# A change to a kernel

A Trainium2 kernel in raw Bass. Each change is traced through the code before it is run; then its result is given, and at the end why.

## The inputs

The reference program's inputs, by name, type and shape:

~~~text
x: float32 [4, 256, 256]
ctx_1024: float32 [4, 256, 128]
fside_BxSx2_0: float32 [4, 256, 2]
g_xattn: float32 [2]
g_ffn: float32 [2]
L0_xattn_in_proj_w: float32 [256, 128]
L0_xattn_conv_w: float32 [256, 1, 4]
L0_xattn_conv_b: float32 [256]
L0_xattn_x_proj_w: float32 [40, 256]
L0_xattn_dt_proj_w: float32 [256, 8]
L0_xattn_dt_proj_b: float32 [256]
L0_xattn_A_log: float32 [256, 16]
L0_xattn_D: float32 [256]
L0_ffn_gate_w: float32 [8, 256]
L0_ffn_gate_proj: float32 [8, 176, 256]
L0_ffn_up_proj: float32 [8, 176, 256]
L0_ffn_down_proj: float32 [8, 256, 176]
L1_xattn_Wq: float32 [256, 256]
L1_xattn_Wkv: float32 [128, 512]
L1_xattn_Wout: float32 [256, 256]
L1_xattn_bout: float32 [256]
L1_ffn_W_gate: float32 [16, 256]
L1_ffn_W_qkv: float32 [768, 256]
~~~

## The kernel

This version passes the check below. Parts that the changes do not touch are left out, as marked.

~~~python
from contextlib import ExitStack
import concourse.bass as bass
from concourse import mybir
F32 = mybir.dt.float32
BF16 = mybir.dt.bfloat16
I32 = mybir.dt.int32
ALU = mybir.AluOpType
ACT = mybir.ActivationFunctionType
AX = mybir.AxisListType
P = 128
B, L, C = 4, 256, 256
T = B * L // P
NT = B * L
CTX = 128
NS, RANK, KCONV = 16, 8, 4
E, FD = 8, 176
NF = E * FD // P
H1, D1 = 32, 8
H2, D2 = 16, 16
EPS = 1e-5
SMALL = 0.05
TWO_PI_HI = 6.28125
TWO_PI_LO = 2.0 * 3.141592653589793 - 6.28125
ROUND = 12582912.0
PI_IN = 3.1415925
RING = 4
UNITS = 2 * B
TURN0 = 14
MAX0 = 18
LAG = 2
def flamingo_program(nc, d, out):
    ctx = ExitStack()
    with ctx:
        def sb(name, shape, dt=F32):
            return ctx.enter_context(nc.sbuf_tensor(name, shape, dt))
        sems = {}
        def S(name):
            if name not in sems:
                sems[name] = ctx.enter_context(nc.semaphore(name))
            return sems[name]
        x = sb("x", [P, T, C])
        xn = sb("xn", [P, T, C])
        xnT = sb("xnT", [P, 2, NT])
        stats = sb("stats", [P, T, 6])
        mv = sb("mv", [P, T, 2])
# ... lines 46 to 65 left out
        tw3 = sb("tw3", [P, T, 96])
        twT = sb("twT", [96, NT], BF16)
        k1T = sb("k1T", [P, 2, NT])
        k2T = sb("k2T", [P, 2, NT])
        vaug = sb("vaug", [P, T, H1, 32])
        cosT = sb("cosT", [P, NT])
        sinT = sb("sinT", [P, NT])
        area = sb("area", [P, 21520])
        used = [0]
        def part(shape, dt=F32, rows=P):
            n = 1
            for s in shape:
                n *= s
            w = n if dt != BF16 else n // 2
            a = area[0:rows, used[0]:used[0] + w]
            used[0] += w
            if dt != F32:
                a = a.bitcast(dt)
            if len(shape) == 2:
                a = a.rearrange("p (a b) -> p a b", a=shape[0])
            elif len(shape) == 3:
                a = a.rearrange("p (a b c) -> p a b c", a=shape[0], b=shape[1])
            return a
        wk1 = part([C]); wk2 = part([C]); wv = part([C]); win = part([C])
        ctxT = part([NT])
        xproj = part([2, 104]); dtw = part([C]); convw = part([2, KCONV]); convb = part([2])
        dtb = part([2]); negA = part([2, NS]); Dp = part([2])
        pos = part([T, 2]); ang = part([T, 8]); rnd = part([T, 8]); trig = part([T, 8])
        ecs = part([2, P], rows=8); csT = part([NT], rows=8)
        sel = part([2 * NS, P], BF16, rows=96)
        dsplit = part([NT], BF16, rows=96)
        zg = part([2, NT]); u = part([2, NT]); dt = part([2, NT]); w = part([2, NT])
        scan0 = used[0]
        xin = part([2, B * (L + 3)]); mid3 = part([NT], rows=P); conv = part([2, NT])
        midb = part([NT], BF16, rows=96); lob = part([NT], BF16, rows=96); hib = part([NT], BF16, rows=96)
        end0 = used[0]
        xp = xin.rearrange("p a (b l) -> p a b l", b=B)
        spare = sb("parts", [P, 3, 2, NT], BF16)
        parts = spare
        second = spare[:, :, :, :].rearrange("p c k t -> p c (k t)").bitcast(F32)
        absx = [xin[:, 0, 0:NT], second[:, 0, :]]
        expx = [conv[:, 0, :], second[:, 1, :]]
        used[0] = scan0
        dA = [part([NT]) for _ in range(2)]
        end0 = max(end0, used[0])
        used[0] = scan0
        dA = [part([NT]) for _ in range(2)]
        Bsb = [area[:, 0:NT], area[:, NT:2 * NT]]
        dBu = part([2, NT]); hst = part([2, NT])
        prod = xn[:, :, :].rearrange("p (a t) c -> p a (t c)", a=2)
        assert max(end0, used[0]) <= 21520, (end0, used[0])
        yT = xnT
        used[0] = 0
        rl = part([T, E]); i1 = part([T, E]); i2 = part([T, E]); tmp8 = part([T, E]); tw = part([T, E])
        m1 = part([T]); m2 = part([T]); mi = part([T]); w1 = part([T]); w2 = part([T]); twb = part([T, E], BF16)
        downT = part([NF, C])
        hid = part([NF, 512])
        free_late = used[0]
        sg = part([2, 512]); h1 = part([2, 512])
        free_sooner = used[0]
        gateT = part([2, E * FD]); upT = part([2, E * FD])
        free_now = used[0]
        used[0] = 0
        Pb = [part([4 * 256]) for _ in range(4)]
        both = used[0]
        PAIR = 2 * 16 * 256 // 2
        slot_at = [21520 - PAIR, 21520 - 2 * PAIR, 21520 - 3 * PAIR, both]
        assert slot_at[0] >= free_now and slot_at[1] >= free_sooner and slot_at[2] >= free_late
        assert both + PAIR <= slot_at[2]
        qs, ks = [], []
        for at in slot_at:
            used[0] = at
            qs.append(part([16, 256], BF16, rows=75))
            ks.append(part([16, 256], BF16, rows=75))
        qs2, qx2 = [], []
        for at in slot_at:
            used[0] = at
            qs2.append(part([H2, 256], BF16))
            qx2.append(part([H2, 256], BF16, rows=19))
        ks2 = tw3[:, :, :].rearrange("p a b -> p (a b)")[:, 0:NT // 2].bitcast(BF16)
        kx2 = twT[0:19, :]
        mx = sb("mx", [P, 2, 2, 16])
# ... lines 148 to 157 left out
        kd = nc.dram_tensor("kd", (H1, 3, 3, D1, NT), BF16, kind="Internal").ap()
        qd = nc.dram_tensor("qd", (H1, 3, D1, NT), BF16, kind="Internal").ap()
        q2d = nc.dram_tensor("q2d", (H2, 3, D2, NT), BF16, kind="Internal").ap()
        gl = sb("gl", [P, T, H2])
        va2 = vaug[:, :, 0, :]
        gi = sb("gi", [P, T, H2]); gm = sb("gm", [P, T]); gt = sb("gt", [P, T, H2]); gs = sb("gs", [P, T])
        kvp = cosT[:, :].rearrange("p (a b) -> p a b", a=2)
        ksv = sb("ksv", [P, T, 2, D2])
        fin = sinT[:, 0:2 * C].rearrange("p (a b) -> p a b", a=2)
        psum = ctx.enter_context(nc.psum_tensor("psum", [P, 8, 512], F32))
        def bank(i, n=1):
            return psum[:, i:i + n, :].rearrange("p a b -> p (a b)")
        dqs = []
        block = ctx.enter_context(nc.Block())
        xt = d["x"].rearrange("b (t p) c -> p (b t) c", p=P)
        ot = out.rearrange("b (t p) c -> p (b t) c", p=P)
        def batch_of(u):
            return 2 * (u // 4) + u % 2
        def half_of(u):
            return u // 2 % 2
        def m_loaded(tag, u):
            return 48 * (u // RING + 1 if tag == "1" else UNITS // RING + 1)
        @block.sync
        def _(sp):
            def load(dst, name, s):
                sp.dma_start(dst, d[name]).then_inc(S(s), 16)
            load(ctxT, "ctxT", "ld_in")
            load(win, "win", "ld_in")
# ... lines 186 to 188 left out
            load(wk2, "wk2", "ld_kv")
            for dst, name in ((convw, "convw"), (convb, "convb"), (xproj, "xproj"), (dtb, "dtb"),
                              (negA, "alog"), (Dp, "dp"), (gates[:, :], "gates"), (ident[:, :], "ident"), (ecs, "ecs"),
                              (sel, "sel"), (consts[:, :], "consts")):
                load(dst, name, "ld_small")
            sp.dma_start(dtw[96:104, :], d["dtw"]).then_inc(S("ld_small"), 16)
            load(wv, "wv", "ld_v")
            for dst, name in ((identb[:, :], "identb"), (maskA[:, :, :], "maskA"),
                              (maskB[:, :, :], "maskB"), (rank8[:, :], "rank8"), (rank16[:, :], "rank16"),
                              (wq1[:, :, :], "wq1"), (wq2[:, :, :], "wq2"), (wout[:, :, :], "wout"),
                              (bout[:, :], "bout"), (wqkv[:, :, :], "wqkv"), (wg16[:, :, :], "wg16"),
                              (wg8[:, :, :], "wg8"), (ex8[:, :, :], "ex8"), (onesr[:, :], "onesr")):
                load(dst, name, "ld_late")
            sp.wait_ge(S("y_gated"), 2)
            for dst, name in ((gateT, "gateT"), (upT, "upT")):
                load(dst, name, "ld_moe")
            load(downT, "downT", "ld_down")
            sp.wait_ge(S("k_parts"), 6)
# ... lines 207 to 212 left out
            def load_k(u):
                k, b = 16 * half_of(u), batch_of(u)
                sp.dma_start(ks[u % RING][0:72, :, :],
                             kd.rearrange("h c a e t -> (c a e) h t")[:, k:k + 16, L * b:L * b + L])\
                  .then_inc(S(f"k_slot{u % RING}"), 16)
            def load_q(u):
                k, b = 16 * half_of(u), batch_of(u)
                for c in range(3):
                    sp.dma_start(qs[u % RING][24 * c:24 * c + 24, :, :],
                                 qd.rearrange("h a e t -> (a e) h t")[:, k:k + 16, L * b:L * b + L])\
                      .then_inc(S(f"q_slot{u % RING}"), 16)
            def first_k(u):
                sp.dma_start(ks[u][72:75, :, :], d["ones3"]).then_inc(S(f"k_slot{u}"), 16)
                load_k(u)
            def store_q(half, k):
                for c in range(3):
                    sp.wait_ge(S(f"q_parts{k}"), 3 * half + c + 1)
                    sp.dma_start(qd[16 * k:16 * k + 16, c, :, 512 * half:512 * half + 512],
                                 parts[:, c, k, 512 * half:512 * half + 512]).then_inc(S("q_stored"), 16)
                sp.wait_ge(S("q_stored"), 48 * (2 * half + k + 1))
            def load_m(u):
                sp.wait_ge(S("m_copied1"), u + 1)
                for c in range(3):
                    sp.dma_start(qs[u % RING][72 + c:73 + c, :, :], mrow[16 * c:16 * c + 16, u % 2, :])\
                      .then_inc(S(f"m_slot{u % RING}"), 16)
# ... lines 238 to 265 left out
            def store_q2(half):
                for k in range(2):
                    for c, name in enumerate(("q2_high", "q2_mid", "q2_low")):
                        sp.wait_ge(S(name), 2 * half + k + 1)
                        sp.dma_start(q2d[8 * k:8 * k + 8, c, :, 512 * half:512 * half + 512],
                                     parts[:, c, k, 512 * half:512 * half + 512]).then_inc(S("q2_stored"), 16)
                sp.wait_ge(S("q2_stored"), 96 * (half + 1))
            def load_q2(b):
                rows_of = q2d.rearrange("h a e t -> (a e) h t")[:, :, L * b:L * b + L]
                for r, n in ((0, 48), (48, 48), (96, 32)):
                    sp.dma_start(qs2[b][r:r + n, :, :], rows_of[0:n]).then_inc(S(f"q_slot{b}"), 16)
                sp.dma_start(qx2[b][0:16, :, :], rows_of[32:48]).then_inc(S(f"q_slot{b}"), 16)
            def load_m2(b):
                sp.wait_ge(S("m_copied2"), b + 1)
                for c in range(3):
                    sp.dma_start(qx2[b][16 + c:17 + c, :, :], mrow[16 * c:16 * c + 16, b % 2, :])\
                      .then_inc(S(f"m_slot{b}"), 16)
# ... lines 283 to 298 left out
        def _(pe):
            def turn_tiles(src_of, at, ready, done):
                for t in range(T):
                    if ready:
                        pe.wait_ge(S(ready), t + 1)
                    for k in range(2):
                        m = pe.transpose(psum[:, at + 2 * k + t // 4, P * (t % 4):P * (t % 4) + P],
                                         src_of(t, k), ident[:, :])
                    m.then_inc(S(done), 1)
            pe.wait_ge(S("ld_in"), 32)
            for k in range(2):
                for c in range(2):
                    m = pe.matmul(bank(2 * k + c), win[:, P * k:P * k + P], ctxT[:, 512 * c:512 * c + 512],
                                  start=True, stop=True)
            m.then_inc(S("inproj"), 1)
            pe.wait_ge(S("ld_kv"), 32)
            for n, wk in enumerate((wk1, wk2)):
                if n:
                    pe.wait_ge(S("xin_copied"), 2)
                for k in range(2):
                    for c in range(2):
                        m = pe.matmul(bank(4 - 4 * n + 2 * k + c), wk[:, P * k:P * k + P],
                                      ctxT[:, 512 * c:512 * c + 512], start=True, stop=True)
                m.then_inc(S("k_proj"), 1)
            pe.wait_ge(S("ld_small"), 16 * 12)
            pe.wait_ge(S("u_ready"), 2)
            pe.wait_ge(S("k1_out"), 2)
            for c in range(2):
                for k in range(2):
                    m = pe.matmul(psum[0:104, 4 + c, :], xproj[:, k, :], u[:, k, 512 * c:512 * c + 512],
                                  start=(k == 0), stop=(k == 1))
            m.then_inc(S("xdbl"), 1)
            pe.wait_ge(S("trig_ready"), 1)
            pe.wait_ge(S("k2_out"), 2)
            for t in range(T):
                m = pe.transpose(psum[0:8, 2 + t // 4, P * (t % 4):P * (t % 4) + P], trig[:, t, :], ident[:, :])
            m.then_inc(S("cs_turned"), 1)
            pe.wait_ge(S("dtlow"), 1)
            for k in range(2):
                for c in range(2):
                    m = pe.matmul(bank((6, 0)[k] + c), dtw[96:104, P * k:P * k + P],
                                  mid3[96:104, 512 * c:512 * c + 512], start=True, stop=True)
                m.then_inc(S("dtpre"), 1)
            def values(t0):
                for t in range(t0, t0 + 4):
                    m = pe.matmul(psum[:, 6 + t // 2 % 2, C * (t % 2):C * (t % 2) + C], ctxT[:, P * t:P * t + P],
                                  wv[:, :], start=True, stop=True)
                m.then_inc(S("v_proj"), 1)
            pe.wait_ge(S("ld_v"), 16)
            pe.wait_ge(S("dtpre_read"), 2)
            values(0)
            pe.wait_ge(S("cs_copied"), 1)
            pe.wait_ge(S("hi_ready"), 1)
            pe.wait_ge(S("split_read"), 1)
            for i in range(2):
                for c in range(2):
                    m = pe.matmul(bank(4 - 2 * i + c), ecs[:, i, :], csT[:, 512 * c:512 * c + 512],
                                  start=True, stop=True)
                m.then_inc(S("cs_spread"), 1)
            units = 2 * NS
            pe.wait_ge(S("split_done"), 1)
            pe.wait_ge(S("dtpre_read"), 4)
            def spread(at, row):
                for c in range(2):
                    m = pe.matmul(bank(at + c), sel[:, row, :], dsplit[:, 512 * c:512 * c + 512],
                                  start=True, stop=True)
                return m
            def add_state(i):
                pe.wait_ge(S("prod_ready"), i + 1)
                if i == 0:
                    pe.wait_ge(S("v_out"), 4)
                if i == NS:
                    pe.wait_ge(S("y_taken"), 1)
                for c in range(2):
                    m = pe.matmul(bank(6 + c), ident[:, :], prod[:, i % 2, 512 * c:512 * c + 512],
                                  start=(i % NS == 0), stop=(i % NS == NS - 1))
                m.then_inc(S("y_sum"), 1)
            def spread_b(i):
                if i >= 2:
                    pe.wait_ge(S("b_copied"), i - 1)
                spread(2 * (i % 2), i % NS).then_inc(S("b_spread"), 1)
            spread_b(0)
            pe.wait_ge(S("v_out"), 2)
            values(4)
            pe.wait_ge(S("cs_out"), 2)
            spread_b(1)
            for i in range(units):
                if i >= 1:
                    pe.wait_ge(S("prod_ready"), i)
                spread(4, NS + i % NS).then_inc(S("c_spread"), 1)
                if i + 2 < units:
                    spread_b(i + 2)
                if i >= 1:
                    add_state(i - 1)
            add_state(units - 1)
            pe.wait_ge(S("b_copied"), units)
            pe.wait_ge(S("y_gated"), 2)
            for t in range(T):
                for k in range(2):
                    m = pe.transpose(psum[:, t // 2, C * (t % 2) + P * k:C * (t % 2) + P * k + P],
                                     yT[:, k, P * t:P * t + P], ident[:, :])
                if t % 2:
                    m.then_inc(S("y_turned"), 1)
            pe.wait_ge(S("ld_late"), 16 * 14)
            pe.wait_ge(S("x1"), 4)
            turn_tiles(lambda t, k: xn[:, t, P * k:P * k + P], 0, "xn1", "n1_turned")
            pe.wait_ge(S("n1_out"), 4)
            for t in range(T):
                for k in range(2):
                    m = pe.matmul(psum[:, 4, E * t:E * t + E], xnT[:, k, P * t:P * t + P], wg8[:, k, :],
                                  start=(k == 0), stop=(k == 1))
            m.then_inc(S("router"), 1)
            pe.wait_ge(S("ld_moe"), 32)
            def weights_of(i):
                c = i // NF
# ... lines 414 to 422 left out
                pe.matmul(bank(3 * (i % 2) + 2), ex8[:, i % NF, :], twT[:, 512 * c:512 * c + 512],
                          start=True, stop=True).then_inc(S("tw_spread"), 1)
            def down(c):
                pe.wait_ge(S("hid_ready"), NF * (c + 1))
# ... lines 427 to 446 left out
            def some_maxima(tag, maxima, s, i, jj, at=0):
                n = 16 * s + 2 * i + jj
                if n >= 2:
                    pe.wait_ge(S("max" + tag), n - 1)
                maxima(s, i, jj, at).then_inc(S("logit" + tag), 1)
            def ready1(u):
                pe.wait_ge(S(f"k_slot{u % RING}"), 16 + 16 * (u // RING + 1))
                pe.wait_ge(S(f"q_slot{u % RING}"), 48 * (u // RING + 1))
            def maxima1(u, i, jj, at):
                qt, g = i // 4, i % 4
                for j in range(2):
                    h = 4 * g + 2 * jj + j
                    m = pe.matmul(psum[:, at + jj, 256 * j:256 * j + 256],
                                  qs[u % RING][0:72, h, P * qt:P * qt + P],
                                  ks[u % RING][0:72, h, :], start=True, stop=True)
                return m
            def turn_m(u, at, tag="1"):
                pe.wait_ge(S("m_parts" + tag), u + 1)
                for qt in range(2):
                    m = pe.transpose(psum[0:48, at, P * qt:P * qt + P], m3[:, u % 2, qt, :], ident[:, :])
                m.then_inc(S("m_turned" + tag), 1)
            def turn_half(half, k, at, ready="xn2", turned="n2_turned"):
                for t in range(4 * half, 4 * half + 4):
                    if k == 0 and ready:
                        pe.wait_ge(S(ready), t + 1)
                    m = pe.transpose(psum[:, at, P * (t % 4):P * (t % 4) + P], xn[:, t, P * k:P * k + P], ident[:, :])
                m.then_inc(S(turned), 1)
            def q_half(half, n, k, at):
                for kk in range(2):
                    m = pe.matmul(bank(at), (wq1, wq2)[n][:, kk, P * k:P * k + P],
                                  xnT[:, kk, 512 * half:512 * half + 512], start=(kk == 0), stop=(kk == 1))
                m.then_inc(S("q_proj"), 1)
            def unit0_maxima(n):
                if n == 0:
                    ready1(0)
                    pe.wait_ge(S("q_out"), 4)
                some_maxima("1", maxima1, 0, n // 2, n % 2, 6)
# ... lines 484 to 520 left out
            def attention(tag, units, first, slots_ready, maxima, probs, values, side):
                for s in range(first, units + LAG + 1):
                    for i in range(8):
# ... lines 524 to 545 left out
                        if i % 2 == 0:
                            G = 4 * u + i // 2 - 1
# ... lines 548 to 572 left out
            def project(half, c, at):
                for t in range(4 * half + 2 * c, 4 * half + 2 * c + 2):
                    dst = psum[:, at, C * (t % 2):C * (t % 2) + C]
                    for k in range(2):
                        pe.matmul(dst, xnT[:, k, P * t:P * t + P], wout[:, k, :], start=(k == 0), stop=False)
                    m = pe.matmul(dst, onesr[:, :], bout[:, :], start=False, stop=True)
                m.then_inc(S("proj1"), 1)
            def gate_logits(half, at):
                for t in range(4 * half, 4 * half + 4):
                    for k in range(2):
                        m = pe.matmul(psum[:, at, H2 * (t % 4):H2 * (t % 4) + H2], xnT[:, k, P * t:P * t + P],
                                      wg16[:, k, :], start=(k == 0), stop=(k == 1))
                m.then_inc(S("gate_logit"), 1)
            def q2_half(half, k, at):
                for kk in range(2):
                    m = pe.matmul(bank(at), wqkv[:, kk, P * k:P * k + P], xnT[:, kk, 512 * half:512 * half + 512],
                                  start=(kk == 0), stop=(kk == 1))
                m.then_inc(S("q2_proj"), 1)
            def keys_values(t, at):
                for kk in range(2):
                    m = pe.matmul(bank(at), xnT[:, kk, P * t:P * t + P], wqkv[:, kk, C:3 * C],
                                  start=(kk == 0), stop=(kk == 1))
                m.then_inc(S("kv_proj"), 1)
            def turn_keys(half, at):
                pe.wait_ge(S("kt_ready"), half + 1)
                for t in range(4):
                    pe.transpose(psum[:, at, P * t:P * t + P], kt[half][:, t, 0:P], ident[:, :])
                    m = pe.transpose(psum[0:19, at + 1, P * t:P * t + P], kt[half][:, t, P:P + 19], ident[:, :])
                m.then_inc(S("ks_turned"), 1)
# ... lines 602 to 646 left out
            def probs1(u, g, kt, at):
                for j in range(4):
                    m = pe.matmul(psum[:, at + j // 2, 256 * (j % 2):256 * (j % 2) + 256],
                                  ks[u % RING][:, 4 * g + j, P * kt:P * kt + P],
                                  qs[u % RING][:, 4 * g + j, :], start=True, stop=True)
                return m
# ... lines 653 to 689 left out
            def ready2(b):
                pe.wait_ge(S("ks_out"), 2 * (b // 2) + 2)
                pe.wait_ge(S(f"q_slot{b}"), 48 * (UNITS // RING) + 64)
# ... lines 693 to 705 left out
            def probs2(b, g, kt, at):
                q0 = P * kt
                n = 256 - q0
                for jj in range(2):
# ... lines 710 to 715 left out
                    m = pe.matmul(o.rearrange("p (j k) -> p j k", j=2)[:, :, 0:P], identb[:, :], maskB[:, :, 0:P],
                                  start=False, stop=True, skip_group_check=True)
                return m
            attention("2", B, 0, ready2, maxima2, probs2, lambda G, kt, j: va2[:, 2 * (G // 4) + kt, :], side2)
        def rotate(eng, step, half, k):
            hs = slice(512 * half, 512 * half + 512)
            q, p2, n = qr[:, k, hs], tmpq_of[half][:, k, :], 4 * half
            def done(ins, c):
                ins.then_inc(S(f"q_parts{k}"), 1)
                eng.wait_ge(S(f"q_parts{k}"), 3 * half + c + 1)
            eng.wait_ge(S("k_stored"), 288)
            eng.wait_ge(S("q_out"), 4 * half + 2 * k + 2)
            step(eng.tensor_tensor(q, q, cosT[:, hs], ALU.mult))
            step(eng.tensor_tensor(p2, p2, sinT[:, hs], ALU.mult))
            step(eng.tensor_tensor(q, q, p2, ALU.add))
            done(eng.tensor_copy(parts[:, 0, k, hs], q), 0)
# ... lines 732 to 736 left out
        def _(act):
            chain = [0]
            def link(ins):
                chain[0] += 1
                ins.then_inc(S("act_chain"), 1)
                act.wait_ge(S("act_chain"), chain[0])
            def rstd_of(n):
                act.wait_ge(S("mv"), n + 1)
                link(act.activation(lnv[:, :], mv[:, :, 1], ACT.Ln, bias=consts[:, 0:1]))
                act.activation(rstd[:, :], lnv[:, :], ACT.Exp, scale=-0.5).then_inc(S("rstd"), 1)
            def rstd_half(half, n=2):
                hs = slice(4 * half, 4 * half + 4)
                act.wait_ge(S(f"mv{n}"), half + 1)
                link(act.activation(lnv[:, hs], mv[:, hs, 1], ACT.Ln, bias=consts[:, 0:1]))
                act.activation(rstd[:, hs], lnv[:, hs], ACT.Exp, scale=-0.5).then_inc(S(f"rstd{n}"), 1)
            def turned_out(half, k, at):
                act.wait_ge(S("n2_turned"), 2 * half + k + 1)
                act.activation(xnT[:, k, 512 * half:512 * half + 512], bank(at), ACT.Copy).then_inc(S("n2_out"), 1)
            def q_out(half, n, k, at):
                act.wait_ge(S("q_proj"), 4 * half + 2 * k + n + 1)
                if half == n == k == 0:
                    act.wait_ge(S("k_parts"), 6)
                dst = tmpq_of[half][:, k, :] if n else qr[:, k, 512 * half:512 * half + 512]
                act.activation(dst, bank(at), ACT.Copy).then_inc(S("q_out"), 1)
            def m_out(u, tag, at):
                act.wait_ge(S("m_turned" + tag), u + 1)
                if u >= 2:
                    act.wait_ge(S(f"m_slot{(u - 2) % RING}"), m_loaded(tag, u - 2))
                act.activation(mrow[:, u % 2, :], psum[0:48, at, 0:256], ACT.Copy).then_inc(S("m_copied" + tag), 1)
            def evacuate(turned, done):
                act.wait_ge(S(turned), 4)
                act.activation(xnT[:, 0, 0:512], bank(0), ACT.Copy).then_inc(S(done), 1)
                act.wait_ge(S(turned), 8)
                act.activation(xnT[:, 0, 512:1024], bank(1), ACT.Copy).then_inc(S(done), 1)
            act.wait_ge(S("inproj"), 1)
            act.wait_ge(S("xin_zero"), 1)
            for k in range(2):
                act.activation(xp[:, k, :, 3:3 + L], bank(2 * k, 2).rearrange("p (b l) -> p b l", b=B),
                               ACT.Copy).then_inc(S("xin_copied"), 1)
            act.wait_ge(S("ld_small"), 16 * 12)
            act.activation(tg[:, :], gates[:, :], ACT.Tanh).then_inc(S("tg"), 1)
# ... lines 778 to 780 left out
            for k in range(2):
                act.activation(k1T[:, k, :], bank(4 + 2 * k, 2), ACT.Copy).then_inc(S("k1_out"), 1)
            for k in range(2):
                act.wait_ge(S("conv_done"), k + 1)
# ... lines 785 to 791 left out
            act.wait_ge(S("xdbl"), 1)
            act.activation(mid3[96:104, :], psum[96:104, 4:6, :].rearrange("p a b -> p (a b)"), ACT.Copy)\
               .then_inc(S("dtlow"), 1)
            act.activation(hib, psum[0:96, 4:6, :].rearrange("p a b -> p (a b)"), ACT.Copy).then_inc(S("hi_ready"), 1)
            for k in range(2):
                act.wait_ge(S("dtpre"), k + 1)
                act.activation(absx[k], bank((6, 0)[k], 2), ACT.Abs, bias=dtb[:, k:k + 1])\
                   .then_inc(S("dtpre_read"), 1)
                act.activation(dt[:, k, :], bank((6, 0)[k], 2), ACT.Relu, bias=dtb[:, k:k + 1])\
                   .then_inc(S("dtpre_read"), 1)
            act.wait_ge(S("dtpre_read"), 3)
            for k in range(2):
                act.activation(expx[k], absx[k], ACT.Exp, scale=-1.0).then_inc(S("exp_ready"), 1)
            act.wait_ge(S("cs_turned"), 1)
            act.activation(csT, psum[0:8, 2:4, :].rearrange("p a b -> p (a b)"), ACT.Copy).then_inc(S("cs_copied"), 1)
            for k in range(2):
                act.wait_ge(S("exp_ready"), k + 1)
                act.activation(w[:, k, :], expx[k], ACT.Ln, bias=consts[:, 1:2]).then_inc(S("ln_ready"), 1)
            def values_out(half):
                act.wait_ge(S("v_proj"), half + 1)
                act.wait_ge(S("vaug_ones"), 1)
                for n in range(2):
                    t = 4 * half + 2 * n
                    act.activation(vaug[:, t:t + 2, :, 0:D1],
                                   bank(6 + n).rearrange("p (t h e) -> p t h e", t=2, h=H1), ACT.Copy)\
                       .then_inc(S("v_out"), 1)
            values_out(0)
            for i, dst in enumerate((cosT, sinT)):
                act.wait_ge(S("cs_spread"), i + 1)
                act.activation(dst[:, :], bank(4 - 2 * i, 2), ACT.Copy).then_inc(S("cs_out"), 1)
            values_out(1)
            for i in range(2 * NS):
                k, n = i // NS, i % NS
                act.wait_ge(S("b_spread"), i + 1)
                if i >= 2:
                    act.wait_ge(S("dBu_ready"), i - 1)
                act.activation(Bsb[i % 2], bank(2 * (i % 2), 2), ACT.Copy).then_inc(S("b_copied"), 1)
                if n == 0:
                    act.wait_ge(S("w_ready"), k + 1)
                if i == 0:
                    act.wait_ge(S("negA"), 1)
                    act.wait_ge(S("dA_zero"), 1)
                if i >= 2:
                    act.wait_ge(S("scanned"), i - 1)
                act.activation(dA[i % 2].rearrange("p (b l) -> p b l", b=B)[:, :, 1:L],
                               dt[:, k, :].rearrange("p (b l) -> p b l", b=B)[:, :, 1:L], ACT.Exp,
                               scale=negA[:, k, n:n + 1]).then_inc(S("dA_ready"), 1)
            rstd_of(1)
            evacuate("n1_turned", "n1_out")
            act.wait_ge(S("m_diff"), 1)
            act.activation(w1, w2, ACT.Exp).then_inc(S("e2"), 1)
            for i in range(2 * NF):
                act.wait_ge(S("gate_up"), 2 * i + 1)
                if i >= 2:
                    act.wait_ge(S("gu_done"), i - 1)
                act.activation(sg[:, i % 2, :], bank(3 * (i % 2)), ACT.Silu).then_inc(S("silu_done"), 1)
                if i == NF + 1:
                    rstd_half(0)
                if i == TURN0:
                    for k in range(2):
                        turned_out(0, k, 6 + k)
                if i in (TURN0 + 1, TURN0 + 2):
                    for n in range(2):
                        q_out(0, n, i - TURN0 - 1, 6 + n)
            m_out(0, "1", 5)
            rstd_half(1)
            def attention(tag, units, first, scale, side):
                for s in range(first, units + LAG + 1):
                    u = s - LAG
                    for i in range(8):
                        if i == 1 and 1 <= s <= units:
                            m_out(s - 1, tag, 7)
                        if 0 <= u < units:
                            n, g, kt = 8 * u + i, 4 * u + i // 2, i % 2
                            act.wait_ge(S("lt" + tag), n + 1)
                            if g >= 2:
                                act.wait_ge(S("o_sum" + tag), g - 1)
                            w2n = 512 - 256 * kt if tag == "2" else 512
                            act.activation(Pb[2 * (g % 2) + kt][:, 0:2 * w2n].rearrange("p (a b) -> p a b", a=2),
                                           psum[:, 2 + 2 * kt:4 + 2 * kt, 0:w2n], ACT.Exp, scale=scale)\
                               .then_inc(S("prob" + tag), 1)
                        G = 4 * u + i // 2 - 1
                        if i % 2 == 0 and 0 <= G < 4 * units:
# ... lines 875 to 877 left out
                            act.activation(osb[:, G // 4 % 2, 256 * (G % 4):256 * (G % 4) + 256], psum[:, 6, 0:256],
                                           ACT.Copy).then_inc(S("o_copied" + tag), 1)
                        side(s, i)
            def side1(s, i):
                job = 8 * (s - LAG) + i - 2
                if 0 <= job < 2:
                    turned_out(1, job, 7)
                if 2 <= job < 6:
                    q_out(1, job % 2, (job - 2) // 2, 7)
                j = 8 * (s - UNITS) + i
                if j == 4:
                    rstd_half(0, 3)
                if j == 8:
                    gate_exp(0)
            def gate_exp(half):
                act.wait_ge(S("gdiff"), half + 1)
                hs = slice(4 * half, 4 * half + 4)
                act.activation(gt[:, hs, :], gt[:, hs, :], ACT.Exp).then_inc(S("gexp"), 1)
            def keys_out(half, at):
                act.wait_ge(S("ks_turned"), half + 1)
                hs = slice(512 * half, 512 * half + 512)
                act.activation(ks2[:, hs], bank(at), ACT.Copy).then_inc(S("ks_out"), 1)
                act.activation(kx2[:, hs], psum[0:19, at + 1, :], ACT.Copy).then_inc(S("ks_out"), 1)
            def half_out(turned, at, done):
                for k in range(2):
                    act.wait_ge(S(turned), k + 3)
                    act.activation(xnT[:, k, 512:1024], bank(at + k), ACT.Copy).then_inc(S(done), 1)
            def side2(s, i):
                j = 8 * s + i
                if j == 4:
                    rstd_half(1, 3)
                if j == 6:
                    half_out("n3_turned", 4, "n3_out1")
                if j == 8:
                    gate_exp(1)
                if j == 15:
                    keys_out(1, 3)
            attention("1", UNITS, LAG, float(D1) ** -0.5, side1)
            keys_out(0, 0)
            half_out("a_turned", 2, "a_out1")
            attention("2", B, 0, float(D2) ** -0.5, side2)
        @block.gpsimd
        def _(pool):
            chain = [0]
            def link(ins):
                chain[0] += 1
                ins.then_inc(S("pool_chain"), 1)
                pool.wait_ge(S("pool_chain"), chain[0])
            pool.memset(vaug[:, :, :, :], 1.0).then_inc(S("vaug_ones"), 1)
            pool.memset(tw3[:, :, :], 0.0).then_inc(S("tw3_zero"), 1)
            for i in range(2 * NS):
                k = i // NS
                if i % NS == 0:
                    pool.wait_ge(S("w_ready"), k + 1)
                pool.wait_ge(S("b_copied"), i + 1)
                if i >= 2:
                    pool.wait_ge(S("scanned"), i - 1)
                pool.tensor_tensor(dBu[:, i % 2, :], w[:, k, :], Bsb[i % 2], ALU.mult).then_inc(S("dBu_ready"), 1)
            pool.wait_ge(S("k1_out"), 2)
            pool.wait_ge(S("k2_out"), 2)
            pool.wait_ge(S("cs_out"), 2)
            for k in range(2):
                link(pool.tensor_tensor(k1T[:, k, :], k1T[:, k, :], cosT[:, :], ALU.mult))
                link(pool.tensor_tensor(k2T[:, k, :], k2T[:, k, :], sinT[:, :], ALU.mult))
            for k in range(2):
                link(pool.tensor_tensor(k1T[:, k, :], k1T[:, k, :], k2T[:, k, :], ALU.add))
                pool.tensor_copy(parts[:, 0, k, :], k1T[:, k, :]).then_inc(S("k_parts"), 1)
                pool.wait_ge(S("k_parts"), 3 * k + 1)
                link(pool.tensor_tensor(k1T[:, k, :], k1T[:, k, :], parts[:, 0, k, :], ALU.subtract))
                pool.tensor_copy(parts[:, 1, k, :], k1T[:, k, :]).then_inc(S("k_parts"), 1)
                pool.wait_ge(S("k_parts"), 3 * k + 2)
                pool.tensor_tensor(parts[:, 2, k, :], k1T[:, k, :], parts[:, 1, k, :], ALU.subtract)\
                    .then_inc(S("k_parts"), 1)
            def maxima_parts(tag, first, last):
                for u in range(first, last):
                    pool.wait_ge(S("max" + tag), 16 * (u + 1))
                    if u >= 2:
                        pool.wait_ge(S("m_turned" + tag), u - 1)
                    o = m3[:, u % 2, :, :]
                    link(pool.tensor_scalar(mr[:, :, :], mx[:, u % 2, :, :], -1.0, 0.0, ALU.mult, ALU.add))
                    link(pool.tensor_copy(mb[:, :, :], mr[:, :, :]))
                    pool.tensor_copy(o[:, :, 0:16], mb[:, :, :])
# ... lines 960 to 974 left out
            def q2_parts(half):
                hs = slice(512 * half, 512 * half + 512)
                for k in range(2):
                    pool.wait_ge(S("q2_read"), 2 * half + k + 1)
                    pool.tensor_copy(parts[:, 1, k, hs], qr[:, k, hs]).then_inc(S("q2_mid"), 1)
                    pool.wait_ge(S("q2_mid"), 2 * half + k + 1)
                    pool.tensor_tensor(parts[:, 2, k, hs], qr[:, k, hs], parts[:, 1, k, hs], ALU.subtract)\
                        .then_inc(S("q2_low"), 1)
# ... lines 983 to 987 left out
        def _(v):
            chain = [0]
            def link(ins):
                chain[0] += 1
                ins.then_inc(S("dve_chain"), 1)
                v.wait_ge(S("dve_chain"), chain[0])
            def norm_stats(n, tiles=range(T), ready=None):
                for t in range(T):
                    if ready:
                        v.wait_ge(S(ready), t // 2 + 1)
                    last = v.bn_stats(stats[:, t, :], x[:, t, :])
                link(last)
                for t in range(T):
                    last = v.bn_aggr(mv[:, t, :], stats[:, t, :])
                last.then_inc(S("mv"), 1)
            def norm_apply(n, name):
                v.wait_ge(S("rstd"), n + 1)
                for t in range(T):
                    v.tensor_scalar(xn[:, t, :], x[:, t, :], mv[:, t, 0:1], rstd[:, t:t + 1],
                                    ALU.subtract, ALU.mult).then_inc(S(name), 1)
            def evacuate(turned, done):
                v.wait_ge(S(turned), 4)
                v.tensor_copy(xnT[:, 1, 0:512], bank(2)).then_inc(S(done), 1)
                v.wait_ge(S(turned), 8)
                v.tensor_copy(xnT[:, 1, 512:1024], bank(3)).then_inc(S(done), 1)
            v.memset(xp[:, :, :, 0:3], 0.0).then_inc(S("xin_zero"), 1)
            v.wait_ge(S("ld_pos"), 16)
# ... lines 1015 to 1019 left out
            for s in range(2):
                c8 = slice(4 * s, 4 * s + 4)
                last = v.tensor_scalar(rnd[:, :, c8], ang[:, :, c8], 1.0 / 6.283185307179586,
                                       0.25 if s == 0 else 0.0, ALU.mult, ALU.add)
            link(last)
            link(v.tensor_scalar(rnd, rnd, ROUND, None, ALU.add))
# ... lines 1026 to 1048 left out
            v.tensor_scalar(negA, negA, -1.0, None, ALU.mult).then_inc(S("negA"), 1)
            v.wait_ge(S("hi_ready"), 1)
            xd = psum[0:96, 4:6, :].rearrange("p a b -> p (a b)")
            rest = mid3[0:96, :]
            v.tensor_tensor(rest, xd, hib, ALU.subtract).then_inc(S("split_read"), 1)
            v.wait_ge(S("split_read"), 1)
            link(v.tensor_copy(midb, rest))
            link(v.tensor_tensor(rest, rest, midb, ALU.subtract))
# ... lines 1057 to 1088 left out
            def take_y(k):
                v.wait_ge(S("y_sum"), NS * (k + 1))
                v.scalar_tensor_tensor(yT[:, k, :], u[:, k, :], Dp[:, k:k + 1], bank(6, 2),
                                       ALU.mult, ALU.add).then_inc(S("y_taken"), 1)
                v.wait_ge(S("y_taken"), k + 1)
                v.tensor_tensor(yT[:, k, :], yT[:, k, :], zg[:, k, :], ALU.mult).then_inc(S("y_gated"), 1)
            for i in range(2 * NS):
                v.wait_ge(S("dA_ready"), i + 1)
                v.wait_ge(S("dBu_ready"), i + 1)
                v.tensor_tensor_scan(hst[:, i % 2, :], dA[i % 2], dBu[:, i % 2, :], 0.0, ALU.mult, ALU.add)\
                 .then_inc(S("scanned"), 1)
# ... lines 1100 to 1111 left out
            def residual(n, turned, banks, gate, name, t0=0):
                for c in range(n):
                    v.wait_ge(S(turned), t0 // 2 + c + 1)
                    xs = x[:, t0 + 2 * c:t0 + 2 * c + 2, :].rearrange("p a b -> p (a b)")
                    v.scalar_tensor_tensor(xs, bank(banks + c), tg[:, gate:gate + 1], xs, ALU.mult, ALU.add)\
                     .then_inc(S(name), 1)
# ... lines 1118 to 1125 left out
            def bc(a, n, tiles=T):
                return a.unsqueeze(2).to_broadcast([P, tiles, n])
            def first_best(val, m, ind, work, best, rank, n, tiles=T):
                link(v.tensor_reduce(m, val, AX.X, ALU.max))
                link(v.tensor_tensor(work, val, bc(m, n, tiles), ALU.is_equal))
                link(v.tensor_tensor(work, work, rank.unsqueeze(1).to_broadcast([P, tiles, n]), ALU.mult))
                link(v.tensor_reduce(best, work, AX.X, ALU.max))
                link(v.tensor_tensor(ind, work, bc(best, n, tiles), ALU.is_equal))
            def half_stats(half, n=2):
                for t in range(4 * half, 4 * half + 4):
                    v.wait_ge(S(f"x{n}"), t // 2 + 1)
                    last = v.bn_stats(stats[:, t, :], x[:, t, :])
                link(last)
                for t in range(4 * half, 4 * half + 4):
                    last = v.bn_aggr(mv[:, t, :], stats[:, t, :])
                last.then_inc(S(f"mv{n}"), 1)
            def half_apply(half, n=2):
                v.wait_ge(S(f"rstd{n}"), half + 1)
                for t in range(4 * half, 4 * half + 4):
                    v.tensor_scalar(xn[:, t, :], x[:, t, :], mv[:, t, 0:1], rstd[:, t:t + 1],
                                    ALU.subtract, ALU.mult).then_inc(S(f"xn{n}"), 1)
            def some_maxima(tag, s, i, jj, at=0):
                qt, g = i // 4, i % 4
                n = P * (qt + 1) if tag == "2" else 256
                v.wait_ge(S("logit" + tag), 16 * s + 2 * i + jj + 1)
                if s >= 2 and i == jj == 0:
                    v.wait_ge(S("m_parts" + tag), s - 1)
                h = 4 * g + 2 * jj
                v.tensor_reduce(mx[:, s % 2, qt, h:h + 2],
                                psum[:, at + jj, 0:2 * n].rearrange("p (j k) -> p j k", j=2),
                                AX.X, ALU.max).then_inc(S("max" + tag), 1)
# ... lines 1157 to 1202 left out
            def attention(tag, units, first, finish, side):
                for s in range(first, units + LAG + 1):
                    u = s - LAG
                    for i in range(8):
                        if s < units:
                            for jj in range(2):
                                some_maxima(tag, s, i, jj)
                        if i in (3, 5) and 0 <= u - 1 < units:
                            finish(u - 1, (i - 3) // 2)
                        side(s, i)
            def finish1(u, qt):
                t, k = 2 * batch_of(u) + qt, half_of(u)
                v.wait_ge(S("o_turned1"), 2 * u + qt + 1)
                o = bank(7).rearrange("p (h e) -> p h e", e=32)
                link(v.reciprocal(rec[:, t, :], o[:, :, D1]))
                v.tensor_tensor(attn[:, t, P * k:P * k + P].rearrange("p (h e) -> p h e", e=D1), o[:, :, 0:D1],
                                rec[:, t, :].unsqueeze(2).to_broadcast([P, 16, D1]), ALU.mult)\
                 .then_inc(S("o_norm1"), 1)
            def half_out(half, k, at, turned, done):
                v.wait_ge(S(turned), 2 * half + k + 1)
                v.tensor_copy(xnT[:, k, 512 * half:512 * half + 512], bank(at)).then_inc(S(done), 1)
            def best_head(half, at):
                hs = slice(4 * half, 4 * half + 4)
                v.wait_ge(S("gate_logit"), half + 1)
                v.tensor_copy(gl[:, hs, :], psum[:, at, 0:4 * H2].rearrange("p (t e) -> p t e", t=4))\
                 .then_inc(S("gl_read"), 1)
                v.wait_ge(S("gl_read"), half + 1)
                first_best(gl[:, hs, :], gm[:, hs], gi[:, hs, :], gt[:, hs, :], gs[:, hs], rank16[:, :], H2, 4)
                v.tensor_tensor(gt[:, hs, :], gl[:, hs, :], bc(gm[:, hs], H2, 4), ALU.subtract)\
                 .then_inc(S("gdiff"), 1)
            def best_weight(half):
                hs = slice(4 * half, 4 * half + 4)
                v.wait_ge(S("gexp"), half + 1)
                link(v.tensor_reduce(gs[:, hs], gt[:, hs, :], AX.X, ALU.add))
                link(v.reciprocal(gm[:, hs], gs[:, hs]))
            def q2_high(half, k, at):
                hs = slice(512 * half, 512 * half + 512)
                v.wait_ge(S("q2_proj"), 2 * half + k + 1)
                if half == k == 0:
                    v.wait_ge(S("q_stored"), 192)
                v.tensor_copy(parts[:, 0, k, hs], bank(at)).then_inc(S("q2_high"), 1)
                v.wait_ge(S("q2_high"), 2 * half + k + 1)
                v.tensor_tensor(qr[:, k, hs], bank(at), parts[:, 0, k, hs], ALU.subtract).then_inc(S("q2_read"), 1)
# ... lines 1246 to 1332 left out
def kernel(**inputs):
# ... lines 1334 to 1340 left out
    def rows(w_t, k=2):
        return w_t.reshape(k, P, -1).transpose(1, 0, 2)
# ... lines 1343 to 1384 left out
    ecs = np.zeros((8, 2, P), np.float32)
    pair = p % D1 // 4 * 2 + p % 4 // 2
    ecs[pair, 0, p] = 1
# ... lines 1388 to 1400 left out
    for name, v in a.items():
        v = np.ascontiguousarray(v)
        arrays["in_" + name] = v
        d[name] = nc.dram_tensor("in_" + name, v.shape, mybir.dt.from_np(v.dtype), kind="ExternalInput").ap()
    out = nc.dram_tensor("out_y", (B, L, C), F32, kind="ExternalOutput").ap()
# ... lines 1406 to 1409 left out
~~~

## The check

Each version is built for the chip and then run in the instruction-level simulator with its race detector on. The run must end, and the outputs must be finite and agree with the reference within bounds. A version can fail by a data race, a semaphore race, a deadlock, NaN or inf, wrong values, a read of memory that it has not written, or a refusal by the build. The simulator fills memory that was never written with NaN and refuses most reads of bytes that still belong to an earlier tile.

## Change 1, to the kernel above

~~~diff
--- before.py
+++ after.py
@@ -347,14 +347,6 @@
             pe.wait_ge(S("ld_v"), 16)
             pe.wait_ge(S("dtpre_read"), 2)
             values(0)
-            pe.wait_ge(S("cs_copied"), 1)
-            pe.wait_ge(S("hi_ready"), 1)
-            pe.wait_ge(S("split_read"), 1)
-            for i in range(2):
-                for c in range(2):
-                    m = pe.matmul(bank(4 - 2 * i + c), ecs[:, i, :], csT[:, 512 * c:512 * c + 512],
-                                  start=True, stop=True)
-                m.then_inc(S("cs_spread"), 1)
             units = 2 * NS
             pe.wait_ge(S("split_done"), 1)
             pe.wait_ge(S("dtpre_read"), 4)
@@ -378,14 +370,25 @@
                     pe.wait_ge(S("b_copied"), i - 1)
                 spread(2 * (i % 2), i % NS).then_inc(S("b_spread"), 1)
             spread_b(0)
+            pe.wait_ge(S("cs_copied"), 1)
+            pe.wait_ge(S("hi_ready"), 1)
+            pe.wait_ge(S("split_read"), 1)
+            for i in range(2):
+                for c in range(2):
+                    m = pe.matmul(bank(4 - 2 * i + c), ecs[:, i, :], csT[:, 512 * c:512 * c + 512],
+                                  start=True, stop=True)
+                m.then_inc(S("cs_spread"), 1)
             pe.wait_ge(S("v_out"), 2)
             values(4)
-            pe.wait_ge(S("cs_out"), 2)
-            spread_b(1)
             for i in range(units):
                 if i >= 1:
                     pe.wait_ge(S("prod_ready"), i)
+                else:
+                    pe.wait_ge(S("cs_out"), 1)
                 spread(4, NS + i % NS).then_inc(S("c_spread"), 1)
+                if i == 0:
+                    pe.wait_ge(S("cs_out"), 2)
+                    spread_b(1)
                 if i + 2 < units:
                     spread_b(i + 2)
                 if i >= 1:
@@ -816,16 +819,17 @@
                                    bank(6 + n).rearrange("p (t h e) -> p t h e", t=2, h=H1), ACT.Copy)\
                        .then_inc(S("v_out"), 1)
             values_out(0)
-            for i, dst in enumerate((cosT, sinT)):
+            def cos_sin_out(i):
                 act.wait_ge(S("cs_spread"), i + 1)
-                act.activation(dst[:, :], bank(4 - 2 * i, 2), ACT.Copy).then_inc(S("cs_out"), 1)
-            values_out(1)
+                act.activation((cosT, sinT)[i][:, :], bank(4 - 2 * i, 2), ACT.Copy).then_inc(S("cs_out"), 1)
             for i in range(2 * NS):
                 k, n = i // NS, i % NS
                 act.wait_ge(S("b_spread"), i + 1)
                 if i >= 2:
                     act.wait_ge(S("dBu_ready"), i - 1)
                 act.activation(Bsb[i % 2], bank(2 * (i % 2), 2), ACT.Copy).then_inc(S("b_copied"), 1)
+                if i == 0:
+                    cos_sin_out(0)
                 if n == 0:
                     act.wait_ge(S("w_ready"), k + 1)
                 if i == 0:
@@ -836,6 +840,9 @@
                 act.activation(dA[i % 2].rearrange("p (b l) -> p b l", b=B)[:, :, 1:L],
                                dt[:, k, :].rearrange("p (b l) -> p b l", b=B)[:, :, 1:L], ACT.Exp,
                                scale=negA[:, k, n:n + 1]).then_inc(S("dA_ready"), 1)
+                if i == 0:
+                    cos_sin_out(1)
+                    values_out(1)
             rstd_of(1)
             evacuate("n1_turned", "n1_out")
             act.wait_ge(S("m_diff"), 1)
~~~

### Trace

1. The diff, hunk by hunk.
 - PE, first hunk: removes the cos/sin spread (`ecs`, `csT`, banks 4-5 then 2-3, `cs_spread`) with its waits on `cs_copied`, `hi_ready` and `split_read`.
 - PE, second hunk: puts that block after `spread_b(0)` (banks 0-1) and before `values(4)` (banks 6-7). The wait `cs_out` 2 and `spread_b(1)` (banks 2-3) go into loop trip 0, after the C spread on banks 4-5, which now waits for `cs_out` 1.
 - ACT, first hunk: the loop over `cosT`, `sinT` becomes `cos_sin_out(i)`. `values_out(1)` leaves its place before the state loop. `cos_sin_out(0)` runs after the first `Bsb[0]` copy.
 - ACT, second hunk: `cos_sin_out(1)` and `values_out(1)` run after the first `dA` activation.

2. Waits of the removed PE block. `cs_copied` >= 1, `hi_ready` >= 1 and `split_read` >= 1 all reappear before the moved matmuls. Between the old and new places stand the waits `split_done` 1, `dtpre_read` 4 and `spread_b(0)`. Does `spread_b(0)` need a wait that left? It writes banks 0-1, last read by ACT's Abs and Relu for k=1 (`bank((6, 0)[k], 2)`), and `dtpre_read` 4 covers both. It reads `dsplit`, covered by `split_done`. Banks 0-1 are in order.

3. Banks 4-5. The moved cos matmuls overwrite x_dbl, whose readers are the `mid3` copy and `hib` copy on ACT and `rest` on DVE. `split_read` follows DVE's read, `hi_ready` follows the `hib` copy, and the DVE read itself waits for `hi_ready`. Then `spread(4, NS)` in trip 0 overwrites cos: `pe.wait_ge(S("cs_out"), 1)` closes that, since increment 1 belongs to `cos_sin_out(0)`. Could increment 2 satisfy it first? Both come from ACT, a strict FIFO, and the second waits on later work; the value 1 can be met only by the first.

4. Banks 2-3. `csT` was copied from them before `cs_copied`, so sin may be written. `spread_b(1)` follows `cs_out` 2, which fires at the completion of the sin copy. Trip 0 then runs `spread_b(2)` with `b_copied` >= 1 on banks 0-1, after the `Bsb[0]` copy has read them. Trip 1 waits `prod_ready` 1, spreads C row 1 and calls `spread_b(3)` with `b_copied` >= 2. Last trip, i=31: C spread, no further B, `add_state(30)`, and then `add_state(31)`. Those counts are unchanged.

5. Banks 6-7. `values(4)` waits `v_out` 2, given by `values_out(0)`. `add_state(0)` waits `v_out` 4, given by `values_out(1)`, now after the first `dA`. The destination banks are therefore read out before the y sum starts.

6. Can the new order hang? ACT trip 0 waits `b_spread` 1, which PE gives before any of the moved waits. ACT then waits `cs_spread` 1; PE reaches it through `cs_copied`, `hi_ready` and `split_read`, all produced before ACT's loop or on DVE. ACT then waits `w_ready` 1, `negA` and `dA_zero`. `negA` is printed ahead of the split on DVE; `w_ready` and `dA_zero` come from left-out DVE lines, and are not guessed at. After them `cs_spread` 2 and `v_proj` 2 are already attainable by PE, because `values(4)` needs only `v_out` 2. PE's wait for `cs_out` 2 ends when ACT passes `dA`. No cycle appears in the printed lines.

7. Now the SBUF side of the ACT move. What bytes does the first `Bsb[0]` copy write? `Bsb = [area[:, 0:NT], area[:, NT:2 * NT]]`, so `Bsb[0]` is columns 0 to 1023 and `Bsb[1]` columns 1024 to 2047. The allocation from offset 0 is `wk1 = part([C]); wk2 = part([C]); wv = part([C]); win = part([C])`: `wk1` 0-255, `wk2` 256-511, `wv` 512-767, `win` 768-1023. Then `ctxT = part([NT])` takes 1024-2047. `Bsb[0]` therefore covers all of `wv`, and `Bsb[1]` all of `ctxT`.

8. Who still reads `wv` at that time? `values(t0)` does `pe.matmul(..., ctxT[:, P * t:P * t + P], wv[:, :], ...)`. `values(4)` reads `wv` four times, for t = 4 to 7.
 Before the change ACT ran `values_out(1)`, whose `act.wait_ge(S("v_proj"), half + 1)` needs 2, before its first `Bsb[0]` write. `v_proj` 2 fires on the last matmul of `values(4)`, so the read preceded the overwrite.
 After the change the ACT stream is `values_out(0)` (`v_proj` 1), then `act.wait_ge(S("b_spread"), 1)`, then `act.activation(Bsb[0], bank(0, 2), ACT.Copy)`.

9. Does any other wait order them? PE issues `spread_b(0)`, giving `b_spread` 1, ahead of `values(4)`. ACT's copy needs `b_spread` 1 and nothing later from PE. In the other direction, PE between `spread_b(0)` and `values(4)` waits `cs_copied` 1, `hi_ready` 1, `split_read` 1 and `v_out` 2. All of these can be complete before the copy; none is `b_copied`. So neither the write waits for the read, nor the read for the write. The matmul completion order on PE does not help, because `b_spread` belongs to an earlier matmul than the four value matmuls. The Trainium skill's architecture overview says the engines run in parallel and are tied only by semaphores, and calls unsynchronised access to the same memory a real hazard.

10. Size of the effect. After `b_spread` 1, PE has four cos/sin matmuls of 512 columns in fp32 before `values(4)`, while ACT copies 1024 columns. The overlap is likely real, and `wv` would hold B rows instead of value weights for tiles 4 to 7, giving wrong `vaug` as well. The ordering fault exists on every schedule.

11. The companion region: `Bsb[1]` over `ctxT`. ACT's trip 1 follows `values_out(1)` in trip 0, which waits `v_proj` 2. That overwrite of columns 1024-2047 is ordered.

12. Other moved reads. The moved cos/sin matmuls read `ecs` and `csT`. Offsets: small operands end at 2558, `pos` to `trig` at 2766, `ecs` at 3022, `csT` at 4046. Neither meets `Bsb` (below 2048) nor the `dA`, `dBu`, `hst` region from 14798. `cosT` and `sinT` are separate tensors; Pool reads them only after its state loop and `cs_out` 2. `Bsb[0]` also covers `win`, `wk1` and `wk2`, whose last matmuls precede `inproj` and `k_proj`; the outputs have been consumed by then.

13. Weighing. The bank hand-overs of steps 2 to 5 hold, and no hang or operand fault shows. The `wv` overwrite of steps 7 to 9 has no ordering at all, since the move dropped `v_proj` 2 from in front of the first `Bsb[0]` write. With the race detector on, this is met at that access, before any comparison of outputs; wrong values would be the consequence. The forecast is a data race between ACT's `Bsb[0]` write and PE's `wv` read in `values(4)`.

Verdict before the run: it fails with a data race (chance of passing: 4 in 100).

### Result

The version failed with a data race.

~~~text
RaceCondition: Single-core race (core 0)
READ(area) without proper synchronization with prior op WRITE(area) which is Activation instruction #27, but this READ is only synchronized with Activation instructions through #26.
Prior Instruction I-3244 : ACT Activation wait:S[b_spread]>=1 out=[dt.float32@area_set:[[21520, 128], [1, 1024]]] in=[dt.float32@psum_set:[[4096, 128], [1, 1024]], 0, 1, 0] func=ActivationFunctionType.Copy  update:S[b_copied]++1
Current Instruction I-344 :  PE Matmult wait:S[v_out]>=2 out=[dt.float32@psum_set+3072:[[4096, 128], [1, 256]]] in=[dt.float32@area_set+512:[[21520, 128], [1, 256]], dt.float32@area_set+1536:[[21520, 128], [1, 128]]] start_tensor_calc=True stop_tensor_calc=True tile_size=(128, 128) tile_position=(0, 0) 
~~~

## Trying a fix

Steps 7 to 9 found it: Activation #27, I-3244, writes `Bsb[0]`; Matmult I-344, reading `area` at 512 (`wv`), knows ACT only through #26. The `wv` reads must precede `b_spread` 1. Moving `values(4)` ahead of `spread_b(0)` keeps the moved cos/sin work.

~~~diff
--- before.py
+++ after.py
@@ -370,4 +370,6 @@
                     pe.wait_ge(S("b_copied"), i - 1)
                 spread(2 * (i % 2), i % NS).then_inc(S("b_spread"), 1)
+            pe.wait_ge(S("v_out"), 2)
+            values(4)
             spread_b(0)
             pe.wait_ge(S("cs_copied"), 1)
@@ -379,6 +381,4 @@
                                   start=True, stop=True)
                 m.then_inc(S("cs_spread"), 1)
-            pe.wait_ge(S("v_out"), 2)
-            values(4)
             for i in range(units):
                 if i >= 1:
~~~

`b_spread` 1 now comes from a matmul behind all of `values(4)`, so the `Bsb[0]` copy follows the `wv` reads. The earlier `v_out` 2 wait needs only `values_out(0)`, whose printed PE inputs come earlier, so no cycle appears. Banks 6-7 keep their hand-over to `add_state(0)`. The remaining risk is a left-out DVE wait before `w_ready` or `dA_zero`, or a second race hidden so far; both look unlikely. Chance of passing: 90 in 100.

The patched version passed the check.

The pass bears out the cause: with the `wv` reads ahead of `b_spread` 1 no race is left in the simulator; the patched version was not run on a chip. The patch cures the fault. It gives up the first B spread standing ahead of `values(4)`. "must precede" is too strong: an ACT wait for `v_proj` 2 before the copy would order the pair too. That left-out DVE waits "look unlikely" was a guess.

## Why change 1 failed

The deciding rule comes from the code's semaphores: the first write to bytes that alias an operand has to be ordered after that operand's last reader. Before the change `values_out(1)` waited for `v_proj` 2 ahead of the first `Bsb[0]` copy. The Trainium skill's architecture overview adds that unsynchronised access to one memory is a real hazard. A chip can therefore load B rows as value weights and compute wrong values (not run).

The trace in hindsight. The forecast was right, and steps 7 to 9 decided it; the message confirms this pair. Step 6 left `w_ready` and `dA_zero` to unprinted DVE lines. The failing run stops too early to settle it, but the patched version keeps the same ACT waits and ends, so that version does not hang in the simulator. The same pass supports the bank hand-overs of steps 2 to 5 there, with `values(4)` now ahead of `spread_b(0)`. The extent of the overlap in step 10 is likely, and was not measured.

To carry over. When a wait is moved behind a write to a buffer that aliases earlier operands, list every operand in those columns and check that its last reader is still ordered before the first write.
